# A change to a kernel

A Trainium2 kernel in Tile. Each change is traced through the code before it is run; then its result is given, and at the end why.

## The inputs

From the reference program:

~~~python
kernel_name = 'mk_cond_resid_d1_seqx_r4_d36b50'
def setup_inputs(seed: int=0):
    np.random.seed(seed)
    _w = jnp.asarray
    def _rec_inputs():
        import jax
        import jax.numpy as jnp
        _rk = jax.random.key(seed)
        x = -0.0005207 + 1.001 * jax.random.normal(jax.random.fold_in(_rk, 1), (8, 512, 256), jnp.float32)
        _lenS = 512 - jax.random.randint(jax.random.fold_in(_rk, 7), (8,), 0, max(1, 512 // 4) + 1, jnp.int32)
        _lenS2 = 512 - jax.random.randint(jax.random.fold_in(_rk, 8), (8,), 0, max(1, 512 // 4) + 1, jnp.int32)
        fside_Bx8_0 = jax.random.uniform(jax.random.fold_in(_rk, 11), (8, 8), jnp.float32, 0.0, 0.556406)
        condB_sharedgateprob = jax.random.uniform(jax.random.fold_in(_rk, 12), (8,), jnp.float32, 0.0, 0.794948)
        return (x, fside_Bx8_0, condB_sharedgateprob)
    x, fside_Bx8_0, condB_sharedgateprob = _rec_inputs()
    def _L0_cond_setup():
        import jax, jax.numpy as jnp
        import numpy as np
        E, B, S, D, F = (8, 2, 256, 256, 1024)
        key = jax.random.key(seed)
        ks = jax.random.split(key, 9)
        sc_d = 1.0 / np.sqrt(D)
        sc_f = 1.0 / np.sqrt(F)
        hidden_states = jax.random.normal(ks[0], (B, S, D), dtype=jnp.float32)
        gating_probs = jax.nn.softmax(jax.random.normal(ks[1], (B, E), dtype=jnp.float32), axis=-1)
        shared_gate_prob = jax.nn.sigmoid(jax.random.normal(ks[2], (B, 1), dtype=jnp.float32))
        Wg = jax.random.normal(ks[3], (E, D, F), dtype=jnp.float32) * sc_d
        Wu = jax.random.normal(ks[4], (E, D, F), dtype=jnp.float32) * sc_d
        Wd = jax.random.normal(ks[5], (E, F, D), dtype=jnp.float32) * sc_f
        Sg = jax.random.normal(ks[6], (D, F), dtype=jnp.float32) * sc_d
        Su = jax.random.normal(ks[7], (D, F), dtype=jnp.float32) * sc_d
        Sd = jax.random.normal(ks[8], (F, D), dtype=jnp.float32) * sc_f
        return {'hidden_states': hidden_states, 'gating_probs': gating_probs, 'shared_gate_prob': shared_gate_prob, 'Wg': Wg, 'Wu': Wu, 'Wd': Wd, 'Sg': Sg, 'Su': Su, 'Sd': Sd}
    _L0_cond_all = _L0_cond_setup()
    _L0_cond_in = {k: v for k, v in _L0_cond_all.items() if k in ('Wg', 'Wu', 'Wd', 'Sg', 'Su', 'Sd')}
    del _L0_cond_all
    return {'x': x, 'fside_Bx8_0': fside_Bx8_0, 'condB_sharedgateprob': condB_sharedgateprob, 'L0_cond_Wg': _L0_cond_in['Wg'], 'L0_cond_Wu': _L0_cond_in['Wu'], 'L0_cond_Wd': _L0_cond_in['Wd'], 'L0_cond_Sg': _L0_cond_in['Sg'], 'L0_cond_Su': _L0_cond_in['Su'], 'L0_cond_Sd': _L0_cond_in['Sd']}
~~~

## The kernel

This version passes the check below.

~~~python
from contextlib import ExitStack
import concourse.bass as bass
import concourse.tile as tile
from concourse import mybir
from concourse.bass import ts
from concourse.masks import make_identity
from concourse._compat import with_exitstack
F32 = mybir.dt.float32
AF = mybir.ActivationFunctionType
ALU = mybir.AluOpType
PSUM = bass.MemoryType.PSUM
@with_exitstack
def kernel_body(
    ctx: ExitStack,
    tc: tile.TileContext,
    x: bass.AP,
    gates: bass.AP,
    shared_gate: bass.AP,
    Wg: bass.AP,
    Wu: bass.AP,
    Wd: bass.AP,
    Sg: bass.AP,
    Su: bass.AP,
    Sd: bass.AP,
    out: bass.AP,
):
    nc = tc.nc
    B, S, D = x.shape
    E, _, F = Wg.shape
    P = 128
    NT = S // P
    NE = E + 1
    NI = 4
    GRP = F // (NI * P)
    NH = B // NI
    CI = (0.0, 1.0, -1.0, 2.0)
    PAIRS = ((1, 0), (0, 2), (3, 0), (1, 2), (3, 1), (3, 2))
    OWN = (0, 1, 2, 3)
    const = ctx.enter_context(tc.tile_pool(name="const", bufs=1))
    wpool = ctx.enter_context(tc.tile_pool(name="w", bufs=5))
    atpool = ctx.enter_context(tc.tile_pool(name="at", bufs=3))
    upool = ctx.enter_context(tc.tile_pool(name="u", bufs=3))
    xpool = ctx.enter_context(tc.tile_pool(name="xp", bufs=4))
    vpool = ctx.enter_context(tc.tile_pool(name="v", bufs=3))
    bpool = ctx.enter_context(tc.tile_pool(name="b", bufs=2))
    ppool = ctx.enter_context(tc.tile_pool(name="p", bufs=6))
    ddpool = ctx.enter_context(tc.tile_pool(name="dd", bufs=8))
    hpool = ctx.enter_context(tc.tile_pool(name="h", bufs=11))
    sumpool = ctx.enter_context(tc.tile_pool(name="sum", bufs=8))
    tpool = ctx.enter_context(tc.tile_pool(name="t", bufs=2))
    apool = ctx.enter_context(tc.tile_pool(name="ap", bufs=1))
    zpool = ctx.enter_context(tc.tile_pool(name="z", bufs=6))
    spool = ctx.enter_context(tc.tile_pool(name="s", bufs=4))
    dpool = ctx.enter_context(tc.tile_pool(name="d", bufs=2))
    iopool = ctx.enter_context(tc.tile_pool(name="io", bufs=2))
    dram = ctx.enter_context(
        tc.tile_pool(name="dram", bufs=1, space=bass.MemoryType.DRAM)
    )
    ps_g = ctx.enter_context(tc.tile_pool(name="ps_g", bufs=3, space=PSUM))
    ps_o = ctx.enter_context(tc.tile_pool(name="ps_o", bufs=1, space=PSUM))
    ident = const.tile([P, P], F32, name="ident")
    make_identity(nc, ident)
    gp = nc.gpsimd
    ve = nc.vector
    def weights(e):
        return (Wg[e], Wu[e], Wd[e]) if e < E else (Sg, Su, Sd)
    coef = const.tile([P, NE, B], F32, name="coef")
    gt = const.tile([P, B, E], F32, name="gt")
    sgt = const.tile([P, B], F32, name="sgt")
    def load_gates():
        nc.scalar.dma_start(
            gt.rearrange("p b e -> p (b e)"),
            gates.rearrange("b e -> (b e)").partition_broadcast(P),
        )
        nc.scalar.dma_start(sgt, shared_gate.partition_broadcast(P))
    def make_coef():
        rest = const.tile([P, B], F32, name="rest")
        gp.tensor_scalar(rest, sgt, -1.0, 1.0, ALU.mult, ALU.add)
        for e in range(E):
            gp.tensor_tensor(coef[:, e, :], gt[:, :, e], rest, ALU.mult)
        gp.tensor_copy(coef[:, E, :], sgt)
    scratch = {}
    outgoing = []
    xhub = {}
    xdram = {}
    turned = [False, False]
    po_next = [0]
    held = [False, False]
    def new_po(name, turns=False):
        k = po_next[0]
        if held[k]:
            k = 1 - k
        if not turns:
            po_next[0] = 1 - k
        return ps_o.tile([P, S], F32, tag=f"po{k}", name=name), k
    def load_rows(pool, tag, b):
        rows = []
        for c in range(2):
            t = pool.tile([P, 2, D], F32, tag=tag, name=f"xin{b}_{c}")
            nc.sync.dma_start(
                t, x[b].rearrange("(p t) d -> p t d", t=NT)[:, 2 * c : 2 * c + 2, :]
            )
            rows.append(t)
        return rows
    def load_turned(to, b):
        at = x[b].rearrange("(c r t) d -> r t c d", r=32, t=NT)
        for k in (1, 0):
            for q in range(4):
                nc.sync.dma_start(
                    to[k][ts(q, 32)].rearrange("r (t c d) -> r t c d", t=NT, d=32),
                    at[:, :, :, ts(4 * k + q, 32)],
                )
    def first_products(u, rows):
        xt = xhub[0, 0] = xpool.tile([P, 2, S], F32, tag="x", name="x0_0")
        banks = []
        for k in range(2):
            pt, n = new_po(f"ptx0_0_{k}")
            turned[n] = True
            banks.append(pt)
        for m in range(2):
            u.bank[0, 0, m] = new_bank(u, m, "c00")
        def half(t, c):
            return t.rearrange("d (l t h) -> d l t h", l=4, h=32)[:, :, 2 * c : 2 * c + 2]
        def bring(c, k):
            at = banks[k].rearrange("d (l t h) -> d t h l", l=4, h=32)
            for t in range(2):
                nc.tensor.transpose(at[:, 2 * c + t], rows[c][:, t, ts(k, P)], ident)
            (nc.scalar.copy if k else ve.tensor_copy)(half(xt[:, k], c), half(banks[k], c))
        def product(c, m):
            nc.tensor.matmul(
                half(u.bank[0, 0, m], c), u.raw[0][:, m, 0], half(xt[:, 0], c),
                start=c == 0, stop=True, skip_group_check=True,
            )
        bring(0, 0)
        bring(0, 1)
        product(0, 0)
        bring(1, 0)
        product(0, 1)
        bring(1, 1)
        product(1, 0)
        product(1, 1)
    def turn_x(h, rows):
        for i in range(1, NI):
            xt = xpool.tile([P, 2, S], F32, tag="x", name=f"x{h}_{i}")
            for n_, k in enumerate((1, 0)):
                pt, n = new_po(f"ptx{h}_{i}_{k}")
                at = pt.rearrange("d (l t h) -> d t h l", l=4, h=32)
                for t in range(NT):
                    nc.tensor.transpose(at[:, t], rows[i][t // 2][:, t % 2, ts(k, P)], ident)
                turned[n] = True
                if k == 1:
                    nc.scalar.copy(xt[:, 1], pt)
                else:
                    ve.scalar_tensor_tensor(
                        xt[:, 0], xt[:, 1], -CI[i], pt, ALU.mult, ALU.add
                    )
                if n_ == 1:
                    xhub[h, i] = xt
                yield
    def prepare(h):
        def tile_of(name):
            return iopool.tile([P, 2, S], F32, tag="io", name=f"{name}{h}")
        for i in range(NI):
            to = xdram[h, i] = dram.tile([P, 2, S], F32, tag=f"xd{h}_{i}", name=f"xd{h}_{i}")
            rows = [
                zpool.tile([P, S], F32, tag="z", name=f"xin{i}_{k}_{h}") for k in range(2)
            ]
            load_turned(rows, NI * h + i)
            yield
            yield
            both = tile_of(f"xt{i}_")
            for k in (1, 0):
                ve.transpose(both[:, k], rows[k])
                if k == 0 and CI[i] != 0.0:
                    ve.scalar_tensor_tensor(
                        both[:, 0], both[:, 1], -CI[i], both[:, 0], ALU.mult, ALU.add
                    )
                yield
            yield
            for k in (1, 0):
                nc.sync.dma_start(to[:, k], both[:, k])
            yield
        for p, (i, j) in enumerate(PAIRS):
            d = CI[i] - CI[j]
            to = dram.tile([P, 3, S], F32, tag=f"xs{h}_{p}", name=f"xs{h}_{p}")
            at = {}
            for n in (i, j):
                at[n] = tile_of(f"f{p}_{n}_")
                nc.sync.dma_start(at[n], xdram[h, n])
            yield
            yield
            v, B_i, B_j = at[i][:, 0], at[i][:, 1], at[j][:, 1]
            gp.tensor_tensor(v, v, at[j][:, 0], ALU.subtract)
            if d != 1.0:
                gp.tensor_scalar(v, v, 1.0 / d, 0.0, ALU.mult, ALU.add)
            yield
            gp.tensor_tensor(B_j, v, B_j, ALU.add)
            yield
            gp.tensor_tensor(B_i, v, B_i, ALU.add)
            yield
            yield
            yield
            for k, made in enumerate((v, B_j, B_i)):
                nc.sync.dma_start(to[:, k], made)
            scratch[h, p] = to
            yield
    def load_x(h, i):
        xhub[h, i] = xpool.tile([P, 2, S], F32, tag="x", name=f"x{h}_{i}")
        nc.sync.dma_start(xhub[h, i], xdram[h, i])
    def x_difference(u, p):
        i, j = PAIRS[p]
        if u.n == 0 and p in (3, 4):
            v = iopool.tile([P, 2, S], F32, tag="io", name=f"v{u.name}_{p}")[:, 0]
        else:
            v = vpool.tile([P, S], F32, tag="v", name=f"v{u.name}_{p}")
        if (u.h, p) not in scratch:
            d = CI[i] - CI[j]
            ve.tensor_sub(v, xhub[u.h, i][:, 0], xhub[u.h, j][:, 0])
            if d != 1.0:
                nc.scalar.mul(v, v, 1.0 / d)
        else:
            nc.sync.dma_start(v, scratch[u.h, p][:, 0])
        u.V[p] = v
    def x_sums(u, p):
        i, j = PAIRS[p]
        v = u.V[p]
        b = bpool.tile([P, 2, S], F32, tag="b", name=f"b{u.name}_{p}")
        if (u.h, p) not in scratch:
            ve.tensor_add(b[:, 0], v, xhub[u.h, j][:, 1])
            gp.tensor_tensor(b[:, 1], v, xhub[u.h, i][:, 1], ALU.add)
            scratch[u.h, p] = dram.tile(
                [P, 3, S], F32, tag=f"xs{u.h}_{p}", name=f"xs{u.h}_{p}"
            )
            u.store.append((scratch[u.h, p], v, b))
        else:
            nc.sync.dma_start(b, scratch[u.h, p][:, 1:3])
        u.VB[p] = b
    def store_forms(u):
        for to, v, b in u.store:
            nc.sync.dma_start(to[:, 0], v)
            nc.sync.dma_start(to[:, 1:3], b)
        u.store = []
    def touch_banks():
        banks = [
            pool.tile([P, S], F32, tag=tag, name=f"touch{tag}{k}")
            for pool, tag, n in ((ps_g, "g0", 3), (ps_g, "g1", 3), (ps_o, "po0", 1), (ps_o, "po1", 1))
            for k in range(n)
        ]
        zero = zpool.tile([P, 2 * S], mybir.dt.bfloat16, tag="z", name="zero")[:, :S]
        ve.memset(zero, 0.0)
        warm = const.tile([P, 1], F32, name="warm")
        nc.scalar.activation(warm, ident[:, 0:1], AF.Silu)
        for bank in banks:
            nc.tensor.matmul(bank, zero[:, 0:P], zero, start=True, stop=True)
    class Unit:
        pass
    units = []
    for h in range(NH):
        for e in range(NE):
            for g in range(GRP):
                u = Unit()
                u.n, u.h, u.e, u.g = len(units), h, e, g
                u.opens = e == 0 and g == 0
                u.closes = e == NE - 1 and g == GRP - 1
                u.name = f"{h}_{e}_{g}"
                u.raw, u.at, u.U, u.W, u.V, u.VB = {}, {}, {}, {}, {}, {}
                u.Ps, u.Ds, u.f, u.bank, u.h_ = {}, {}, {}, {}, {}
                u.sg, u.rows, u.cols, u.X, u.store = {}, {}, {}, {}, []
                u.sums = []
                u.ad, u.Ud, u.Wd = {}, {}, {}
                units.append(u)
    def load_w(u, i, queue=nc.sync):
        if i not in u.raw:
            u.raw[i] = wpool.tile([P, 2, 2, P], F32, tag="w", name=f"w{u.name}_{i}")
        t = u.raw[i]
        for m in range(2):
            queue.dma_start(
                t[:, m],
                weights(u.e)[m][:, ts(NI * u.g + i, P)].rearrange(
                    "(k p) f -> p k f", p=P
                ),
            )
    def make_at(u, i):
        raw = u.raw[i]
        if CI[i] == 0.0:
            u.at[i] = raw[:, :, 1]
            return
        t = atpool.tile([P, 2, P], F32, tag="at", name=f"at{u.name}_{i}")
        at_of(t, CI[i], raw[:, :, 0], raw[:, :, 1])
        u.at[i] = t
    def at_of(t, c, a, A):
        if c == -1.0:
            gp.tensor_tensor(t, A, a, ALU.subtract)
        else:
            gp.tensor_tensor(t, a, A, ALU.add)
            if c == 2.0:
                gp.tensor_tensor(t, t, a, ALU.add)
    def w_difference(u, p):
        i, j = PAIRS[p]
        U = upool.tile([P, 2, P], F32, tag="u", name=f"u{u.name}_{p}")
        gp.tensor_tensor(U, u.at[i], u.at[j], ALU.subtract)
        u.U[p] = U
    def w_sums(u, p):
        i, j = PAIRS[p]
        d = CI[i] - CI[j]
        W = bpool.tile([P, 2, 2, P], F32, tag="wb", name=f"wb{u.name}_{p}")
        a = [u.raw[k][:, :, 0] for k in (i, j)]
        if d != 1.0:
            for r in range(2):
                nc.scalar.mul(W[:, r], a[r], d)
                a[r] = W[:, r]
        gp.tensor_tensor(W[:, 0], u.U[p], a[0], ALU.subtract)
        gp.tensor_tensor(W[:, 1], a[1], u.U[p], ALU.subtract)
        u.W[p] = W
    def load_d(u):
        t = dpool.tile([P, NI, D], F32, tag="wd", name=f"wd{u.name}")
        r0 = NI * u.g * P
        nc.sync.dma_start(
            t, weights(u.e)[2][r0 : r0 + NI * P].rearrange("(c p) d -> p c d", p=P)
        )
        u.raw_d = t
    def make_ad(u):
        a, A = u.raw_d[:, :, 0:P], u.raw_d[:, :, P : 2 * P]
        t = dpool.tile([P, NI - 1, P], F32, tag="ad", name=f"ad{u.name}")
        for i in range(NI):
            u.ad[i] = A[:, i]
            if CI[i] != 0.0:
                u.ad[i] = t[:, i - 1]
                at_of(u.ad[i], CI[i], a[:, i], A[:, i])
        u.a2 = dpool.tile([P, NI, P], F32, tag="a2", name=f"a2{u.name}", bufs=1)
        gp.tensor_scalar(u.a2, a, 2.0, 0.0, ALU.mult, ALU.add)
    def d_forms(u, p):
        i, j = PAIRS[p]
        lo, hi = min(i, j), max(i, j)
        U = upool.tile([P, P], F32, tag="ud", name=f"ud{u.name}_{p}", bufs=6)
        gp.tensor_tensor(U, u.ad[i], u.ad[j], ALU.subtract)
        W = upool.tile([P, 2, P], F32, tag="wd", name=f"wd{u.name}_{p}", bufs=6)
        at, d = U.unsqueeze(1).to_broadcast([P, 2, P]), CI[i] - CI[j]
        for c, a in ((2.0, u.a2), (1.0, u.raw_d)):
            if d >= c:
                gp.tensor_tensor(W, at, a[:, lo : hi + 1 : hi - lo, 0:P], ALU.subtract)
                at, d = W, d - c
        u.Ud[p] = U
        u.Wd[p] = {lo: W[:, 0], hi: W[:, 1]}
    def new_bank(u, m, name, spare=False):
        if spare and u.n == 0:
            turned[m] = False
            return ps_o.tile([P, S], F32, tag=f"po{m}", name=f"{name}{m}_{u.name}")
        return ps_g.tile([P, S], F32, tag=f"g{m}", name=f"{name}{m}_{u.name}")
    def finish(u, m, i, j, bank):
        if m == 0:
            s = spool.tile([P, S], F32, tag="sg", name=f"sg{i}{j}_{u.name}")
            nc.scalar.activation(s, bank, AF.Silu)
            u.sg[i, j] = s
        else:
            b = NI * u.h + j
            t = hpool.tile([P, S], F32, tag="h", name=f"h{i}{j}_{u.name}")
            ve.scalar_tensor_tensor(
                t, u.sg[i, j], coef[:, u.e, b : b + 1], bank, ALU.mult, ALU.mult
            )
            u.h_[i, j] = t
    def P_step(u, i, m):
        if (i, i, m) not in u.bank:
            bank = u.bank[i, i, m] = new_bank(u, m, f"c{i}{i}", i == 3)
            nc.tensor.matmul(
                bank, u.raw[i][:, m, 0], xhub[u.h, i][:, 0], start=True, stop=True
            )
        bank = u.bank[i, i, m]
        if i < 3:
            t = ppool.tile([P, S], F32, tag="p", name=f"P{i}{m}_{u.name}")
            nc.scalar.copy(t, bank)
            u.Ps[i, m] = t
        for p, (k, j) in enumerate(PAIRS):
            if max(k, j) == i:
                o = u.Ps[min(k, j), m]
                t = o
                if i < 3:
                    t = zpool.tile([P, S], F32, tag="z", name=f"f{k}{j}{m}_{u.name}")
                if k == i:
                    ve.tensor_sub(t, o, bank)
                else:
                    ve.tensor_sub(t, bank, o)
                u.f[p, m] = t
    def Q_step(u, i, m):
        bank = u.bank[i, i, m]
        nc.tensor.matmul(
            bank, u.at[i][:, m], xhub[u.h, i][:, 1],
            start=False, stop=True, skip_group_check=True,
        )
        t = ddpool.tile([P, S], F32, tag="dd", name=f"D{i}{m}_{u.name}")
        u.Ds[i, m] = t
        if u.n == 0 and m == 1:
            nc.scalar.copy(t, bank)
        finish(u, m, i, i, bank)
        if u.n or m == 0:
            nc.scalar.copy(t, bank)
    def seed(u, p):
        i, j = PAIRS[p]
        for m in range(2):
            u.bank[j, i, m] = new_bank(u, m, f"c{j}{i}")
            nc.scalar.copy(u.bank[j, i, m], u.f[p, m])
    def R1_step(u, p, m):
        i, j = PAIRS[p]
        bank = u.bank[j, i, m]
        nc.tensor.matmul(
            bank, u.U[p][:, m], u.V[p], start=False, stop=True, skip_group_check=True
        )
        other = new_bank(u, m, f"c{i}{j}")
        u.bank[i, j, m] = other
        ve.tensor_sub(other, u.Ds[j, m], bank)
    def R_step(u, p, m, r):
        i, j = PAIRS[p] if r == 0 else PAIRS[p][::-1]
        bank = u.bank[i, j, m]
        nc.tensor.matmul(
            bank, u.W[p][:, r, m], u.VB[p][:, r],
            start=False, stop=True, skip_group_check=True,
        )
        if r == 1:
            ve.tensor_add(bank, bank, u.Ds[j, m])
        finish(u, m, i, j, bank)
    def h_sums(u, p):
        i, j = PAIRS[p]
        if u.n + 1 == len(units):
            return
        u.X[p] = tpool.tile([P, S], F32, tag="t", name=f"X{p}_{u.name}")
        ve.tensor_sub(u.X[p], u.h_[j, i], u.h_[i, j])
        for k, l in ((i, j), (j, i)):
            for which, n in (("rows", k), ("cols", l)):
                u.sums.append((which, n, (k, l)))
    def add_sum(u):
        which, n, at = u.sums.pop(0)
        sums = getattr(u, which)
        first = n not in sums
        if first:
            sums[n] = sumpool.tile([P, S], F32, tag="sum", name=f"{which}{n}_{u.name}")
        gp.tensor_tensor(sums[n], u.h_[n, n] if first else sums[n], u.h_[at], ALU.add)
    def flush_sums(u, which, n):
        while any(w == which and k == n for w, k, _ in u.sums):
            add_sum(u)
    def closes(u):
        return u.n + (2 if u.h + 1 == NH else 1) == len(units) * (u.h + 1) // NH
    def down(u, acc):
        def tile_of(key):
            acc[key] = apool.tile(
                [P, S], F32, tag=f"acc{key[0]}{key[1]}", name=f"acc{key[0]}{key[1]}_{u.h}"
            )
            return acc[key]
        def put(key, bank, s):
            if key not in acc:
                if s == 1.0:
                    nc.scalar.copy(tile_of(key), bank)
                else:
                    nc.scalar.mul(tile_of(key), bank, s)
            elif s == 1.0:
                ve.tensor_add(acc[key], bank, acc[key])
            elif s == -1.0:
                ve.tensor_sub(acc[key], acc[key], bank)
            else:
                ve.scalar_tensor_tensor(acc[key], bank, s, acc[key], ALU.mult, ALU.add)
        def seeded(key, w, b):
            po, k = new_po(f"{key[0]}{key[1]}_{u.name}")
            full = key in acc and not turned[k]
            turned[k] = False
            if full:
                nc.scalar.copy(po, acc[key])
            nc.tensor.matmul(
                po, w, b, start=not full, stop=True, skip_group_check=full
            )
            return po, full
        def carried(key, w, b):
            po, full = seeded(key, w, b)
            if full:
                nc.scalar.copy(acc[key], po)
            else:
                put(key, po, 1.0)
            return po if full else acc[key]
        def single(key, w, b):
            po, k = new_po(f"{key[0]}{key[1]}_{u.name}")
            turned[k] = False
            nc.tensor.matmul(po, w, b, start=True, stop=True)
            return po, k
        def pair(p):
            i, j = PAIRS[p]
            d = CI[i] - CI[j]
            A, k = single(("r", p), u.Wd[p][i], u.h_[i, j])
            put(("B", j), A, 1.0)
            held[k] = True
            yield
            args = u.Wd[p][j], u.h_[j, i]
            if p in OWN and not closes(u):
                carried(("S", p), *args)
            else:
                if p in OWN:
                    o, full = seeded(("S", p), *args)
                    if not full:
                        ve.tensor_add(o, o, acc["S", p])
                else:
                    o, _ = single(("s", p), *args)
                put(("B", i), o, -1.0)
                put(("V", p), o, -1.0)
            yield
            nc.tensor.matmul(
                A, u.Ud[p], u.X[p], start=False, stop=True, skip_group_check=True
            )
            if closes(u):
                ve.tensor_add(A, A, acc["V", p])
                put(("b", i), A, 1.0 / d)
                put(("b", j), A, -1.0 / d)
            else:
                put(("V", p), A, 1.0)
            held[k] = False
            po_next[0] = 1 - k
            yield
        done = {}
        for what in (0, 1, 2, 3, 4, "p0", "q0", 5, "q1", "p1", "q2", "p2", "q3", "p3"):
            if isinstance(what, int):
                yield from pair(what)
                continue
            i = int(what[1])
            if what[0] == "p":
                flush_sums(u, "rows", i)
                done[what] = carried(("b", i), u.raw_d[:, i, 0:P], u.rows[i])
            else:
                flush_sums(u, "cols", i)
                if closes(u):
                    carried(("B", i), u.ad[i], u.cols[i])
                else:
                    po, _ = single(("q", i), u.ad[i], u.cols[i])
                    put(("B", i), po, 1.0)
                done[what] = True
            if closes(u) and f"p{i}" in done and f"q{i}" in done:
                if CI[i] != 0.0:
                    put(("B", i), done[f"p{i}"], -CI[i])
                for r in (0, 1):
                    ends[u.h, i, r] = acc["bB"[r], i]
            yield
    def residual(acc, h):
        for i in range(NI):
            c, b, B = CI[i], acc["b", i], acc["B", i]
            v, A = xhub[h, i][:, 0], xhub[h, i][:, 1]
            for to, x_, s in ((b, v, 1.0), (b, A, c), (B, A, 1.0 + c * c), (B, v, c)):
                if s == 1.0:
                    ve.tensor_add(to, to, x_)
                elif s == -1.0:
                    ve.tensor_sub(to, to, x_)
                elif s != 0.0:
                    ve.scalar_tensor_tensor(to, x_, s, to, ALU.mult, ALU.add)
                else:
                    continue
                yield
    BACK = [(0, 1), (0, 0), (2, 1), (2, 0), (1, 1), (1, 0), (3, 1), (3, 0)]
    backs = {}
    def turn_back(h, i, r):
        if i not in backs:
            backs[i] = iopool.tile([P, S // 32, 2, 32], F32, tag="io", name=f"to{h}_{i}")
        t = backs[i]
        ve.transpose(t[:, :, r], ends.pop((h, i, r)).rearrange("p (c d) -> p c d", d=32))
        if (i, 1 - r) not in BACK[BACK.index((i, r)):]:
            del backs[i]
            at = out[NI * h + i].rearrange("s (k q d) -> q s k d", k=2, d=32)
            for q in range(4):
                outgoing.append((at[q], t[ts(q, 32)]))
    last_rows = {}
    tails = {}
    ended = {}
    end_rows = {}
    def end_step(kind, i):
        if kind == "turn":
            t = iopool.tile([P, 2, S], F32, tag="io", name=f"end{i}")
            for r in range(2):
                ve.transpose(t[:, r], ends.pop((NH - 1, i, r)))
            ended[i] = t
        elif kind == "store":
            to = end_rows[i] = dram.tile([S, D], F32, tag=f"end{i}", name=f"endrows{i}")
            at = to.rearrange("(c r t) d -> r t c d", r=32, t=NT)
            for r in range(2):
                for q in range(4):
                    outgoing.append((
                        at[:, :, :, ts(4 * r + q, 32)],
                        ended[i][ts(q, 32), r].rearrange("r (t c d) -> r t c d", t=NT, d=32),
                    ))
        else:
            at = end_rows[i].rearrange("(p t) d -> p t d", t=NT)
            last_rows[i] = xpool.tile([P, NT, D], F32, tag="x", name=f"endin{i}")
            nc.sync.dma_start(last_rows[i], at)
    def tail(u, i, j, c):
        first = (j, c) not in tails
        if first:
            pool, tag = (ps_g, f"g{c}") if j == 2 else (ps_o, f"po{c}")
            tails[j, c] = pool.tile([P, 2, D], F32, tag=tag, name=f"tail{j}_{c}")
        for t in range(2):
            nc.tensor.matmul(
                tails[j, c][:, t], u.h_[i, j][:, ts(2 * c + t, P)], u.raw_d[:, i],
                start=first and t == 0, stop=True, skip_group_check=True,
            )
    def store_rows(j, c):
        b = NI * (NH - 1) + j
        xr = last_rows[j][:, 2 * c : 2 * c + 2]
        for t in (0, 1) if j == NI - 1 and c == 1 else (slice(0, 2),):
            ve.tensor_add(xr[:, t], tails[j, c][:, t], xr[:, t])
            at = out[b].rearrange("(p c t) d -> p c t d", c=2, t=2)[:, c]
            nc.sync.dma_start(at[:, t], xr[:, t])
    def hub_steps(u):
        crowded = u.opens or u.n + 1 == len(units)
        steps = "Q00 Q01 P10 P11 P20 P21 Q10 Q11 Q20 Q21 P30 P31 R00 "
        for what in (steps + ("R01 Q30 Q31" if crowded else "Q30 R01 Q31")).split():
            yield what[0], int(what[1]), int(what[2])
    def gate_up(u, nxt):
        def differences(p):
            x_difference(u, p)
            w_difference(u, p)
        def sums(p):
            x_sums(u, p)
            w_sums(u, p)
        for p, make in ((0, w_difference), (0, w_sums), (1, w_difference), (1, w_sums)):
            make(u, p)
        if u.n:
            make_at(u, 3)
        w_difference(u, 2)
        ahead = ((0, x_difference), (0, x_sums), (1, x_difference), (1, x_sums), (2, x_difference))
        if u.n:
            for p, make in ahead:
                make(u, p)
        step = 0
        for kind, i, m in hub_steps(u):
            if (kind, i, m) == ("P", 3, 0) and u.n or (kind, i, m) == ("Q", 1, 0) and u.n == 0:
                seed(u, 0)
            if (kind, i, m) == ("P", 3, 0) and u.n == 0:
                seed(u, 1)
            if kind == "Q":
                Q_step(u, i, m)
            elif kind == "P":
                P_step(u, i, m)
                if u.n == 0 and m == 1 and i in (1, 3):
                    for p, make in ahead[:2] if i == 1 else ahead[2:3]:
                        make(u, p)
            else:
                R1_step(u, 0, m)
            step += 1
            if step == 2 and u.n and nxt is not None:
                make_ad(u)
            if step in (3, 5, 7, 9, 11, 13) and u.n and nxt is not None:
                d_forms(u, (step - 3) // 2)
            yield
        if u.n == 0:
            for p, make in ahead[3:]:
                make(u, p)
            make_ad(u)
            for p in range(len(PAIRS)):
                d_forms(u, p)
        for p in range(len(PAIRS)):
            last = p + 1 == len(PAIRS)
            if p + 3 < len(PAIRS):
                differences(p + 3)
            if nxt is not None:
                if p >= 2:
                    load_w(nxt, p - 2)
                    if p < 5:
                        make_at(nxt, p - 2)
            store_forms(u)
            if p == 5 and nxt is not None:
                load_d(nxt)
            if not last and u.n:
                seed(u, p + 1)
            for m in range(2):
                if not last:
                    R1_step(u, p + 1, m)
                elif nxt is not None:
                    P_step(nxt, 0, m)
                yield
                for r in range(2):
                    R_step(u, p, m, r)
                    if m == 1 and r == 1:
                        h_sums(u, p)
                        if u.n == 0 and p + 2 < len(PAIRS):
                            seed(u, p + 2)
                        if p + 2 < len(PAIRS):
                            sums(p + 2)
                    yield
    HUB = "GGD" * 8
    BLOCK = "GGDGGDGGD"
    ORDER = HUB + BLOCK * 6
    FIRST = "TGGTGGTGG" + "G" * 16 + BLOCK * 5
    LAST = HUB + BLOCK + "GGXGGXGGX" * 5 + "X" * 17
    TAILS = [
        tuple(int(n) for n in what)
        for what in (
            "000 100 001 101 200 201 300 301 110 111 010 011 210 211 310 311 "
            "220 020 120 221 021 121 330 030 130 331 031 131 320 321 230 231"
        ).split()
    ]
    END_STEPS = {
        7: (("turn", 0), ("store", 0)), 16: (("turn", 1), ("store", 1)),
        20: (("turn", 2), ("store", 2)), 24: (("turn", 3), ("store", 3)),
        22: (("load", 0),), 31: (("load", 1),), 38: (("load", 2),), 45: (("load", 3),),
    }
    TAKE = 22
    ends = {}
    since_close = 1000
    AHEAD_AT = (8, 11, 14, 17, 20)
    REST_IN, REST_AT = range(11, 16), (7, 13, 19)
    BACK_AT = (6,10,11,13,15,18,20,23)
    HAND = {mybir.EngineType.PE, mybir.EngineType.Pool}
    by_hand = ExitStack()
    by_hand.enter_context(
        tc.manual_schedule(engines=HAND | {mybir.EngineType.Activation})
    )
    load_w(units[0], 0, nc.scalar)
    load_gates()
    touch_banks()
    loaded = []
    for i in range(NI):
        loaded.append(load_rows(hpool, "h", i))
        if i:
            load_w(units[0], i)
    turning = turn_x(0, loaded)
    first_products(units[0], loaded[0])
    for m in range(2):
        P_step(units[0], 0, m)
    load_d(units[0])
    make_coef()
    for i in range(NI):
        make_at(units[0], i)
    behind, acc, ahead = iter(()), {}, prepare(1)
    for u in units:
        final = u.closes
        if u.opens and u.h:
            since_close = 0
        nxt = units[u.n + 1] if u.n + 1 < len(units) else None
        g = gate_up(u, nxt)
        nG = nD = 0
        for what in FIRST if u.n == 0 else LAST if nxt is None else ORDER:
            if what == "G":
                if nG == TAKE:
                    for _ in behind:
                        pass
                    if u.opens:
                        acc = {}
                        rest = residual(acc, u.h)
                    behind = down(u, acc) if nxt is not None else iter(())
                if final and nxt is not None and nG in (18, 21, 24, 27):
                    load_x(u.h + 1, (nG - 18) // 3)
                if nxt is None:
                    for what_, i in END_STEPS.get(nG, ()):
                        end_step(what_, i)
                if outgoing:
                    nc.sync.dma_start(*outgoing.pop(0))
                if nG > TAKE and nG % 2 == 0 and u.sums:
                    add_sum(u)
                for _ in range(2 if u.n and units[u.n - 1].opens else 1):
                    if nG < TAKE and u.n and units[u.n - 1].sums:
                        add_sum(units[u.n - 1])
                next(g)
                nG += 1
            elif what == "T":
                for _ in range(2):
                    next(turning, None)
            elif what == "X":
                i, j, c = TAILS.pop(0)
                tail(u, i, j, c)
                if all(at[1:] != (j, c) for at in TAILS):
                    store_rows(j, c)
            else:
                next(behind, None)
                since_close += 1
                nD += 1
                if u.n >= 2 and nD in AHEAD_AT:
                    next(ahead, None)
                if nD in REST_AT and u.n % (len(units) // NH) in REST_IN:
                    next(rest, None)
                if u.opens and since_close in BACK_AT:
                    turn_back(u.h - 1, *BACK[BACK_AT.index(since_close)])
        for _ in g:
            pass
        if u.closes:
            for _ in ahead:
                pass
        if u.n == 0:
            by_hand.close()
            by_hand.enter_context(tc.manual_schedule(engines=HAND))
        for _ in turning:
            pass
    by_hand.close()
_INS = [
    "x",
    "fside_Bx8_0",
    "condB_sharedgateprob",
    "L0_cond_Wg",
    "L0_cond_Wu",
    "L0_cond_Wd",
    "L0_cond_Sg",
    "L0_cond_Su",
    "L0_cond_Sd",
]
_OUTS = [((8, 512, 256), "float32")]
def kernel(**inputs):
    import numpy as _np
    import concourse.bacc as _bacc
    import concourse.tile as _tile
    from concourse import mybir as _mybir
    from concourse.bass_utils import run_bass_kernel_spmd as _run
    nc = _bacc.Bacc("TRN2", target_bir_lowering=False, num_devices=1)
    arrays, args = {}, []
    for name in _INS:
        a = _np.ascontiguousarray(inputs[name])
        arrays[f"in_{name}_dram"] = a
        args.append(nc.dram_tensor(f"in_{name}_dram", a.shape, _mybir.dt.from_np(a.dtype), kind="ExternalInput").ap())
    for i, (shape, dtype) in enumerate(_OUTS):
        dt = _mybir.dt.from_np(_np.dtype(dtype))
        args.append(nc.dram_tensor(f"out_{i}_dram", shape, dt, kind="ExternalOutput").ap())
    with _tile.TileContext(nc) as tc:
        kernel_body(tc, *args)
    r = _run(nc, [arrays], core_ids=[0])
    got = tuple(r.results[0][f"out_{i}_dram"] for i in range(len(_OUTS)))
    return got[0]
~~~

## The check

Each version is built for the chip and then run in the instruction-level simulator with its race detector on. The run must end, and the outputs must be finite and agree with the reference within bounds. A version can fail by a data race, a semaphore race, a deadlock, NaN or inf, wrong values, a read of memory that it has not written, or a refusal by the build. The simulator fills memory that was never written with NaN and refuses most reads of bytes that still belong to an earlier tile. Tile gives a tile its slot at its first write; tiles of one tag take their slots in the order in which the code first writes them, while other ready work may be reordered; a deadlock over slots is found when the kernel is built.

## Change 1, to the kernel above

~~~diff
--- before.py
+++ after.py
@@ -366,10 +366,13 @@
                 bank, u.raw[i][:, m, 0], xhub[u.h, i][:, 0], start=True, stop=True
             )
         bank = u.bank[i, i, m]
-        if i < 3:
-            t = ppool.tile([P, S], F32, tag="p", name=f"P{i}{m}_{u.name}")
+        if i < 3 or u.n == 0:
+            pool, tag = (ppool, "p") if i < 3 else (sumpool, "sum")
+            t = pool.tile([P, S], F32, tag=tag, name=f"P{i}{m}_{u.name}")
             nc.scalar.copy(t, bank)
             u.Ps[i, m] = t
+            if i == 3:
+                bank = t
         for p, (k, j) in enumerate(PAIRS):
             if max(k, j) == i:
                 o = u.Ps[min(k, j), m]
@@ -405,9 +408,10 @@
         nc.tensor.matmul(
             bank, u.U[p][:, m], u.V[p], start=False, stop=True, skip_group_check=True
         )
-        other = new_bank(u, m, f"c{i}{j}")
-        u.bank[i, j, m] = other
-        ve.tensor_sub(other, u.Ds[j, m], bank)
+    def other_step(u, p, m):
+        i, j = PAIRS[p]
+        other = u.bank[i, j, m] = new_bank(u, m, f"c{i}{j}")
+        ve.tensor_sub(other, u.Ds[j, m], u.bank[j, i, m])
     def R_step(u, p, m, r):
         i, j = PAIRS[p] if r == 0 else PAIRS[p][::-1]
         bank = u.bank[i, j, m]
@@ -522,12 +526,9 @@
                 done[what] = carried(("b", i), u.raw_d[:, i, 0:P], u.rows[i])
             else:
                 flush_sums(u, "cols", i)
-                if closes(u):
-                    carried(("B", i), u.ad[i], u.cols[i])
-                else:
-                    po, _ = single(("q", i), u.ad[i], u.cols[i])
-                    put(("B", i), po, 1.0)
-                done[what] = True
+                po, _ = single(("q", i), u.ad[i], u.cols[i])
+                put(("B", i), po, 1.0)
+                done[what] = po
             if closes(u) and f"p{i}" in done and f"q{i}" in done:
                 if CI[i] != 0.0:
                     put(("B", i), done[f"p{i}"], -CI[i])
@@ -621,7 +622,7 @@
         if u.n:
             for p, make in ahead:
                 make(u, p)
-        step = 0
+        step, first = 0, [("P", 1, 1), ("Q", 2, 1), ("P", 3, 1)]
         for kind, i, m in hub_steps(u):
             if (kind, i, m) == ("P", 3, 0) and u.n or (kind, i, m) == ("Q", 1, 0) and u.n == 0:
                 seed(u, 0)
@@ -631,11 +632,12 @@
                 Q_step(u, i, m)
             elif kind == "P":
                 P_step(u, i, m)
-                if u.n == 0 and m == 1 and i in (1, 3):
-                    for p, make in ahead[:2] if i == 1 else ahead[2:3]:
-                        make(u, p)
             else:
                 R1_step(u, 0, m)
+                other_step(u, 0, m)
+            if u.n == 0 and (kind, i, m) in first:
+                p, make = ahead[first.index((kind, i, m))]
+                make(u, p)
             step += 1
             if step == 2 and u.n and nxt is not None:
                 make_ad(u)
@@ -670,6 +672,8 @@
                 yield
                 for r in range(2):
                     R_step(u, p, m, r)
+                    if r == 0 and not last:
+                        other_step(u, p + 1, m)
                     if m == 1 and r == 1:
                         h_sums(u, p)
                         if u.n == 0 and p + 2 < len(PAIRS):
@@ -698,12 +702,12 @@
     ends = {}
     since_close = 1000
     AHEAD_AT = (8, 11, 14, 17, 20)
-    REST_IN, REST_AT = range(11, 16), (7, 13, 19)
+    REST_IN, REST_AT = range(11, 16), (13, 18, 23)
     BACK_AT = (6,10,11,13,15,18,20,23)
     HAND = {mybir.EngineType.PE, mybir.EngineType.Pool}
     by_hand = ExitStack()
     by_hand.enter_context(
-        tc.manual_schedule(engines=HAND | {mybir.EngineType.Activation})
+        tc.manual_schedule(engines=HAND | {mybir.EngineType.Activation, mybir.EngineType.DVE})
     )
     load_w(units[0], 0, nc.scalar)
     load_gates()
~~~

### Trace

1. The hunks, in order.
- H1, `P_step`: in unit 0, `i == 3` copies its bank (tags `po0`, `po1`) into a new SBUF tile of tag `sum`, and the three subtractions read that copy.
- H2, `R1_step` is split: the `other` bank (tags `g0`, `g1`, bufs 3 each) and its `tensor_sub` move into `other_step`.
- H3, `down`: the `q` products always use `single` and `put`; `done[what]` holds `po`.
- H4, `hub_steps` loop: `other_step(u, 0, m)` follows `R1_step`; in unit 0 `ahead[0..2]` are issued after P11, Q21, P31 (tags `v`, `b`).
- H5, pair loop: `other_step(u, p + 1, m)` follows `R_step(u, p, m, 0)`.
- H6: `REST_AT` becomes (13, 18, 23).
- H7: VectorE joins `manual_schedule` during unit 0.

2. H1, tag `sum`, bufs 8. Tiles `P30` and `P31` are written by `nc.scalar.copy(t, bank)` and read only by `ve.tensor_sub(t, o, bank)` in the same call. The `rows` and `cols` tiles of unit 0 are first written in `add_sum` after `nG > TAKE`; the eight of them (four rows, four cols) fill the tag, and the two early tiles are free long before. No pool grows. Both inputs are SBUF fp32 starting at partition 0. `Q_step` takes `u.bank[i, i, m]` afresh, so Q30 still accumulates in the `po0` bank. Closed.

3. H2 and H5, operands. `other_step(u, p+1, m)` reads `u.bank[j, i, m]` after `R1_step` accumulated there and before `R_step(u, p+1, m, 1)` adds to it, as the fused version did. `u.Ds[j, m]` with j in {0, 2, 0, 2, 1, 2} was written by `Q_step` in the hub. One PSUM input only. `R_step(u, p+1, m, 0)` reads `u.bank[i, j, m]` one trip later, after the write.

4. H2 and H5, slots of tag `g0` in a middle unit, in write order: c00, c11, c22, c01 (seed 0), c33, c10 (other 0), c20 (seed 1), c02 (other 1), c03 (seed 2), c30 (other 2). Can c20 wait on a release behind it? It is written at the top of p = 0, while c01, c33, c10 hold the slots; c33 is released by Q30's readers, which come earlier. c02 is now written after `R_step(u, 0, m, 0)`, whose `finish` releases c10. Seed 2 follows the release of c01 at r = 1. At p = 5, `last` skips `other_step`, and `P_step(nxt, 0, m)` takes c00 beside two live banks: three in all. The allocation now comes later than before, so the count fits.

5. H5, written bits. `other` is seeded by VectorE and then takes a matmul with `start=False`. The Trainium skill, "PSUM — Partial Sum Buffer", states that VectorE and ScalarE writes leave the bits alone and that such a matmul adds only where the bit is set. `touch_banks` wrote all 512 columns of every `g` bank, and each later `start=True` matmul in `P_step` rewrites all 512 columns. Transposes go only to `po` banks. Whichever `g` slot `other` gets, its bits are set.

6. H3. In a closing unit `single` runs `start=True`, then `put(("B", i), po, 1.0)` gives `acc + po`, the sum that `carried` formed. `done["q…"]` is only tested for membership. Does the new bank displace `done[f"p{i}"]`, a PSUM tile when `full`? Order "p0", "q0": p0 takes bank k, `po_next` flips, q0 takes 1 − k; CI[0] = 0, so nothing is read. "q1", "p1": q1 takes k, p1 takes 1 − k, and `put(("B", 1), done["p1"], -1.0)` reads it before the yield. The same holds for 2 and 3. `held` is False outside `pair`. One `new_po` call per step, as before.

7. H4 in unit 0. The crowded order is Q00 Q01 P10 P11 P20 P21 Q10 Q11 Q20 Q21 P30 P31 R00 R01 Q30 Q31. `ahead[0]`, `x_difference(u, 0)`, runs at P11 and reads `xhub[0, 1]`, `xhub[0, 0]`. `FIRST` begins "TGGTGGTGG"; each T runs two yields of `turn_x`, and `xhub[h, i] = xt` is set before the second, so x1 exists after the first T, x2 after the second, x3 after the third. `x_sums(u, 0)` moves to Q21; `u.VB[0]` is first read by `R_step` at p = 0. `x_difference(u, 1)` at P31 reads x0 and x2. `ahead[3:]` follows the loop unchanged. R00 finds `u.V[0]`. All five forms are still made once.

8. H6. `len(units)` = 2·9·2 = 36, 18 a half. `ORDER` holds 8 + 18 = 26 D, so nD reaches 13, 18 and 23. Units 11..15 give 15 calls. `residual` yields 2 times for c = 0 and 4 times each for the other three: 14. All terms are added. `acc["b", i]` and `acc["B", i]` exist from the first unit's `down`, and `load_x(u.h + 1, …)` comes in unit 17, after the last read of `xhub`. The additions commute with `put`; `carried` copies `acc` in and out within one step, so none falls between.

9. H7 fixes VectorE to code order in unit 0 alongside TensorE, GpSimd and ScalarE. A deadlock needs a first write whose slot is released only by a reader written later. What `manual_schedule` does inside is not printed; the count below assumes code order.

10. Tag `g0` in unit 0: three touch tiles, c00, c11 (P10), c22 (P20), c01 (seed 0, before Q10), c20 (seed 1, before P30), c10 (other 0). c01 needs c00, released by Q00's `finish` and copy. c20 needs c11, released at Q10. c10 needs c22, released at Q20. c33 sits in `po0`. At p = 0, c02 follows `R_step(u, 0, 0, 0)`, which frees c10; seed 2 follows r = 1, which frees c01. Without H5 the write of c02 would have stood ahead of that release; H5 removes this cycle for `g1`, where the reader of c10 is on VectorE. Tag `g1` runs the same sequence.

11. Tags `z`, `p`, `v`, `h` in unit 0. `z`, bufs 6: `zero`, freed after the touch matmuls, then f10, f02, f12 for both m: six. `p`: six tiles, six slots. `v`, bufs 3: V0, V1, V2; p = 3, 4 use `io`; V5 is written at p = 2, after `store_forms` at p = 0 and R1 released V0. `h`, bufs 11: eight `xin` tiles, h00 at Q01 is the ninth; all `xin` are read by the third T, before P20. `sg`, bufs 4: each is read by the m = 1 `finish` of the same pair. `po`: c33 waits on the x3 banks, read earlier. `prepare(1)` starts at `u.n >= 2`. No wait points forward.

12. Weighing. No race, unwritten read or wrong sum follows from steps 2 to 8. The riskiest new point is the `g1` write in `other_step` under VectorE's fixed order; `if r == 0 and not last:` places it after the release it needs. A slot deadlock at build time is the remaining possibility, in tags traced only in part (`t`, `b`, `dd`). The forecast is a pass.

Verdict before the run: it passes the check (chance of passing: 82 in 100).

### Result

The version passed the check. It also gave the right result on a Trainium2 chip.

## Why change 1 passed

A near version deadlocked:

~~~text
DeadlockException: Deadlock detected!
Tile w0_0_1_1_574 (needed by I-575, InstDMACopy from kernel.py::277) is waiting for a slot of tag 'w' of pool 'w' (bufs=5); all of that tag's slots are held by w0_0_0_0_124, w0_0_0_1_157, w0_0_0_2_164, w0_0_0_3_171, w0_0_1_0_520.
Tile wd0_1_0_1153 (needed by I-1154, InstDMACopy from kernel.py::318) is waiting for a slot of tag 'wd' of pool 'd' (bufs=2); all of that tag's slots are held by wd0_0_0_199, wd0_0_1_677.
Tile c021_0_0_0_433 (needed by I-434, InstTensorTensor from kernel.py::413) is waiting for a slot of tag 'g1' of pool 'ps_g' (bufs=3); all of that tag's slots are held by c011_0_0_0_312, c101_0_0_0_362, c201_0_0_0_340.
[cut]
~~~

From that version to this one:

~~~diff
--- before.py
+++ after.py
@@ -409,7 +409,8 @@
             bank, u.U[p][:, m], u.V[p], start=False, stop=True, skip_group_check=True
         )
-        other = new_bank(u, m, f"c{i}{j}")
-        u.bank[i, j, m] = other
-        ve.tensor_sub(other, u.Ds[j, m], bank)
+    def other_step(u, p, m):
+        i, j = PAIRS[p]
+        other = u.bank[i, j, m] = new_bank(u, m, f"c{i}{j}")
+        ve.tensor_sub(other, u.Ds[j, m], u.bank[j, i, m])
     def R_step(u, p, m, r):
         i, j = PAIRS[p] if r == 0 else PAIRS[p][::-1]
@@ -634,4 +635,5 @@
             else:
                 R1_step(u, 0, m)
+                other_step(u, 0, m)
             if u.n == 0 and (kind, i, m) in first:
                 p, make = ahead[first.index((kind, i, m))]
@@ -671,4 +673,6 @@
                 for r in range(2):
                     R_step(u, p, m, r)
+                    if r == 0 and not last:
+                        other_step(u, p + 1, m)
                     if m == 1 and r == 1:
                         h_sums(u, p)
~~~

The tight place is tag `g1` (`ps_g`, bufs=3) in unit 0, where the change adds VectorE to `manual_schedule`. The deciding rule is stated under "The check", and the message agrees with it: a tile takes its slot at its first write, so on an engine held to code order that write must not stand ahead of the reads that free a slot when all of those reads are on the same engine.

In the near version `R1_step` for pair 1, m = 1 issued `ve.tensor_sub(other, ...)` into `c021_0_0_0_433` (I-434) before any `R_step` of pair 0, m = 1. The message names the three holders: `c011`, `c101`, `c201`. Each is read last by `finish`, which for m = 1 is `ve.scalar_tensor_tensor`, and all three reads were written after I-434 on the same engine. The waits on tags `w` and `wd` are likely downstream of that stall.

Now `if r == 0 and not last: other_step(u, p + 1, m)` places the write after `R_step(u, p, m, 0)`, whose `finish` frees `c101`.

The original kernel has the fused lines too. There VectorE was outside `manual_schedule`, so `finish` could be moved ahead of the waiting write. Tag `g0` has no such cycle, because `finish` for m = 0 reads the bank on ScalarE.

The trace in hindsight. Step 10 decided it: it listed c01, c20, c10 as the live banks and saw that c02 must follow the VectorE reader of c10 in `g1`, the same tiles that the message names. The count for tag `p` in step 11 leaves out two tiles: `P_step(nxt, 0, m)` at p = 5 writes two more, after the seeds have read the older ones.

Step 9 rested on an assumption, code order under `manual_schedule`, whose body is not printed; the near version's deadlock agrees with it. Step 5 left out `first_products`, which also starts a `g` bank (`start=c == 0`); its two halves cover all 512 columns, so the bits end set. The doubt of step 12 over tags `t`, `b`, `dd` is settled by the build. The chip run, apart from the simulator, supports step 5.

To carry over. When an engine is added to `manual_schedule`, list for each full pool tag which tiles hold the slots at every first write on that engine, and check that the last reader of one holder does not stand later in the same engine's code order.
